# A change to a kernel

A Trainium2 kernel in raw Bass. Each change is traced through the code before it is run; then its result is given, and at the end why.

## The inputs

From the reference program:

~~~python
kernel_name = 'mk_prb_d2_jaxref_r8_587b2d'
~~~

The reference program's inputs, by name, type and shape:

~~~text
L0_attn_query: float32 [4, 1024, 128]
L0_attn_key: float32 [4, 256, 128]
L0_attn_value: float32 [4, 256, 128]
L0_attn_in_proj_weight: float32 [384, 128]
L0_attn_out_proj_weight: float32 [128, 128]
L0_ffn_w_gate: float32 [352, 128]
L0_ffn_w_up: float32 [352, 128]
L0_ffn_w_down: float32 [128, 352]
L1_attn_Wq: float32 [128, 128]
L1_attn_Wk: float32 [128, 128]
L1_attn_Wv: float32 [128, 128]
L1_attn_Wo: float32 [128, 128]
L1_attn_bo: float32 [128]
L1_attn_Wconv: float32 [128, 128, 3]
L1_ffn_gate_w: float32 [128, 8]
L1_ffn_bias: float32 [8]
L1_ffn_up_w: float32 [8, 128, 512]
L1_ffn_up_b: float32 [8, 512]
L1_ffn_down_w: float32 [8, 512, 128]
L1_ffn_down_b: float32 [8, 128]
L1_ffn_sw_up: float32 [128, 512]
L1_ffn_sb_up: float32 [512]
L1_ffn_sw_down: float32 [512, 128]
L1_ffn_sb_down: float32 [128]
~~~

## The kernel

This version passes the check below. Parts that the changes do not touch are left out, as marked.

~~~python
from contextlib import ExitStack
import concourse.bass as bass
from concourse import mybir
ALU = mybir.AluOpType
ACT = mybir.ActivationFunctionType
F32 = mybir.dt.float32
BF16 = mybir.dt.bfloat16
F32R = mybir.dt.float32r
I32 = mybir.dt.int32
U32 = mybir.dt.uint32
AX = mybir.AxisListType
P = 128
B, T, E = 4, 1024, 128
H, D = 16, 8
TILES = B * T // P
CHUNK = 512
CHUNKS = B * T // CHUNK
CT = CHUNK // P
INNER = 352
FPB = 16
STRIDE = 3
KEYS1 = 1 + (T - STRIDE) // STRIDE + 1
EXPERTS, HID = 8, 512
HT = HID // P
GH = 4
GROUPS = H // GH
PARTS = 3
PROWS = 6 * D
KROWS = 2 * PROWS
VW = 32
EPS = 1e-5
LOW0 = -1e30
LOW1 = -1e9
EXPONENT = 0x7F800000
MAGIC = 1.5 * 2.0 ** 22
START = 1
TUNING = [(13, 2800, 300, 2200, 400), (13, 2500, 300, 2200, 200)]
BEHIND = 2
FIXED = 48
# ... lines 40 to 46 stand in the diff
    "attention": """
        scores_ready maxima_done split_steps maxima_turned maxima_copied maxima_stored scores_t_ready
        exp_done unseen_zeroed pv_done v_staged o_copied o_turned inverse_done o_done""",
    "between": """
        o_staged o_turned ot_copied projected x_added stats_done moment_steps root_steps xn_ready
# ... lines 52 to 61 left out
TOPK = 2
SLOT_TILES = (B * T * TOPK - EXPERTS) // CHUNK + EXPERTS
SLOTS = SLOT_TILES * CHUNK
ROW = E + 2
NOWHERE = 1 << 24
HALF = HT * P
BLOCK = 4 * HALF
CUTS = 2 * (EXPERTS + 1)
BATCH_CUTS = CUTS // (B - 1)
BATCH_SENDS = TOPK * TILES // B
# ... lines 72 to 80 stand in the diff
def fp4_scales(eng, x, amax, scale, inverse, step, base, scale_free=None):
    eng.tensor_reduce(amax, x, AX.X, ALU.max, apply_absolute_value=True).then_inc(step, 1)
    eng.wait_ge(step, base + 1)
    if scale_free is not None:
        eng.wait_ge(*scale_free)
    eng.tensor_scalar(scale, amax, 1.0 / 6.0, 1e-12, ALU.mult, ALU.max).then_inc(step, 1)
    eng.wait_ge(step, base + 2)
    eng.reciprocal(amax, scale).then_inc(step, 1)
    eng.wait_ge(step, base + 3)
    eng.tensor_scalar(inverse, amax, 1.0 - 2.0 ** -23, None, ALU.mult).then_inc(step, 1)
    eng.wait_ge(step, base + 4)
def fp4_round(eng, x, v, m, inverse, step, base):
    wide = [x.shape[0], x.shape[1], FPB]
    eng.tensor_tensor(v, x, inverse.unsqueeze(2).broadcast_to(wide), ALU.mult).then_inc(step, 1)
    eng.wait_ge(step, base + 1)
    eng.tensor_scalar(m.bitcast(I32), v.bitcast(I32), EXPONENT, None, ALU.bitwise_and).then_inc(step, 1)
    eng.wait_ge(step, base + 2)
    eng.tensor_scalar(m, m, 1.0, MAGIC, ALU.max, ALU.mult).then_inc(step, 1)
    eng.wait_ge(step, base + 3)
    eng.tensor_tensor(v, v, m, ALU.add).then_inc(step, 1)
    eng.wait_ge(step, base + 4)
# ... lines 102 to 236 stand in the diff
    dve.tensor_tensor(tmp, stats[:, :, 1], stats[:, :, 4], ALU.subtract).then_inc(step, 1)
    dve.tensor_tensor(var, stats[:, :, 2], stats[:, :, 5], ALU.add).then_inc(step, 1)
    dve.wait_ge(step, base + 3)
    dve.tensor_scalar(mean, mean, 0.5, None, ALU.mult).then_inc(step, 1)
    dve.scalar_tensor_tensor(tmp, tmp, 0.25, tmp, ALU.mult, ALU.mult).then_inc(step, 1)
    dve.wait_ge(step, base + 5)
    dve.scalar_tensor_tensor(var, var, 1.0 / (2 * n_half), tmp, ALU.mult, ALU.add).then_inc(step, 1)
# ... lines 244 to 251 left out
K_ROW_PARTS = (0, 0, 0, 1, 1, 2)
Q_ROW_PARTS = ((0, 3), (3, 2), (5, 1))
LOADS = 2 * (len(Q_ROW_PARTS) + 1)
Q_STORES, K_STORES = 16 * PARTS, 16 * len(K_ROW_PARTS)
def store_parts(sp, where, rows, parts, first, count, stored):
    for row, part in enumerate(rows):
        dst = where[:, row, :, :, bass.ds(first, count)].rearrange("g d a t -> g (d a) t")
        sp.dma_start(dst, parts[:, part, :]).then_inc(stored, 16)
def load_operands(sp, sb, dram, layer, keys, b, g):
    loaded = sb["loaded"][g]
    for odd in range(2):
        r0 = PROWS * odd
        for product, n in Q_ROW_PARTS:
            src = dram[f"q{layer}"][2 * g + odd, 0:n, :, :, bass.ds(b * T, T)].rearrange("n d a t -> (n d) a t")
            sp.dma_start(sb["qp"][g][r0 + product * D:r0 + (product + n) * D, odd:GH:2, 0:T], src).then_inc(loaded, 16)
        src = dram[f"k{layer}"][2 * g + odd, :, :, :, bass.ds(b * keys, keys)].rearrange("n d a t -> (n d) a t")
        sp.dma_start(sb["kp"][g][r0:r0 + PROWS, :, 0:keys], src).then_inc(loaded, 16)
def qk_parts(sb):
    spare = sb["o"][:, :, :].rearrange("p a e -> p (a e)").bitcast(BF16)
    each = PARTS * CHUNK
    return [[spare[:, (2 * par + i) * each:(2 * par + i + 1) * each].rearrange("p (r t) -> p r t", r=PARTS)
             for i in range(2)] for par in range(2)]
def store_qk(sp, sb, dram, n, par):
    s = sb["counts"]["project"]
    for i, (where, rows, stored) in enumerate((("q0", range(PARTS), "q_stored"), ("k0", K_ROW_PARTS, "k_stored"))):
# ... lines 277 to 344 stand in the diff
                pe.wait_ge(s["xqt_copied"], START + n)
                for t in range(CT):
                    last = pe.transpose(p_xq[:, t * P:(t + 1) * P], xq[:, t * P:(t + 1) * P], sb["ident"][:, :])
# ... lines 348 to 369 stand in the diff
                act.wait_ge(s["xn_turned"], START + n + 1)
                act.wait_ge(s["v_projected"], START + n)
# ... lines 372 to 407 stand in the diff
            return ctx.enter_context(nc.sbuf_tensor(name, shape, dt))
        def bank(name):
            return ctx.enter_context(nc.psum_tensor(name, [P, 512], F32))
        NB = INNER // FPB
        REST = INNER % P
# ... lines 413 to 416 left out
        am, sc, inv = (tmp(n, [P, 2 * NB]) for n in ("f_am", "f_sc", "f_inv"))
# ... lines 418 to 422 left out
        s = sb["counts"]["ffn"]
        HS = 2 + 4 + 5
        flat = lambda a: a[:, :, :].rearrange("p a b -> p (a b)")
        block = ctx.enter_context(nc.Block())
        @block.sync
        def _(sp):
            store_qk(sp, sb, dram, CHUNKS - 1, 1)
            for par in range(2):
                sp.wait_ge(sb["counts"]["project"][f"q_stored{par}"], START + Q_STORES * CHUNKS // 2)
                sp.wait_ge(sb["counts"]["project"][f"k_stored{par}"], START + K_STORES * CHUNKS // 2)
            sp.wait_ge(sb["later_in"], 16 * sb["later_loads"])
            for g in range(GROUPS):
                sp.wait_ge(s["operand_cleared"], START + g + 1)
                load_operands(sp, sb, dram, 0, T, 0, g)
            slots = dram["slots"].rearrange("(p r) c -> p r c", p=P)
            share = SLOTS // P // 4
            for c in range(4):
                sp.dma_start(slots[:, c * share:(c + 1) * share, :],
                             sb["empty_row"][:, :].unsqueeze(1).broadcast_to([P, share, ROW])).then_inc(sb["later_in"], 16)
        @block.gpsimd
        def _(pool):
            def stage(i):
                pool.wait_ge(s["gate_up_done"], START + 2 * i)
                pool.tensor_copy(xs[:, :], sb["big"][:, bass.ds(i * 2 * P, 2 * P)]).then_inc(s["x_staged"], 1)
# ... lines 447 to 606 left out
        before = []
# ... lines 608 to 634 left out
        for _, entry in sorted(out, key=lambda x: x[0]):
# ... lines 636 to 655 left out
def attention(nc, io, sb, dram, layer):
    geo = Geometry(layer)
    F, S, M = geo.F, geo.S, len(geo.masked)
    v_all = sb[f"v{layer}"]
    mask_s = [sb["mask_s0"][:, :]] if layer == 0 else [sb["mask_s1"][:, r, :] for r in range(STRIDE)]
    with ExitStack() as ctx:
        def tmp(name, shape, dt=F32):
            return ctx.enter_context(nc.sbuf_tensor(f"a{layer}_{name}", shape, dt))
        def sem(name):
            return ctx.enter_context(nc.semaphore(f"a{layer}_{name}"))
# ... lines 666 to 675 left out
        p_st = [ctx.enter_context(nc.psum_tensor(f"a{layer}_pst{i}", [P, 2, 512], F32)) for i in range(2)]
        p_o = ctx.enter_context(nc.psum_tensor(f"a{layer}_po", [P, 512], F32))
        p_turn = ctx.enter_context(nc.psum_tensor(f"a{layer}_pt", [P, 512], F32))
# ... lines 679 to 683 left out
        block = ctx.enter_context(nc.Block())
# ... lines 685 to 843 left out
                                     start=st["first"] and half == 0, stop=st["last"], tile_position=(0, VW * j),
# ... lines 845 to 885 left out
        def _(act):
            def run(b, schedule, last):
                for what, g, k, part in schedule:
# ... lines 889 to 893 left out
                            .then_inc(s["maxima_copied"], 1)
                    if what == "pair":
                        st, local = geo.steps[k], g * S + k
                        if part == 0:
# ... lines 898 to 904 stand in the diff
                            i for i, st in enumerate(geo.steps) if st["c"] == k))
                        act.wait_ge(s["o_turned"], since["o_turned"] + 2 * n + k)
                        act.activation(o_raw[:, :], p_o[:, :], ACT.Copy).then_inc(s["o_copied"], 1)
# ... lines 908 to 910 left out
        def _(dve):
            def fill(b, g, k):
# ... lines 913 to 968 left out
    pool.tensor_copy(sb["rows"][:, :, E:E + 1].bitcast(I32), sb["home"][:, choice, :].unsqueeze(2)).then_inc(p["rows_set"], 1)
    pool.tensor_copy(sb["rows"][:, :, E + 1:E + 2], sb["gates"][:, :, choice].unsqueeze(2)).then_inc(p["rows_set"], 1)
    pool.wait_ge(p["rows_set"], START + 2 * choice + 2)
def between_layers(nc, sb, dram):
    BT = T // P
    KT = -(-KEYS1 // P)
    with ExitStack() as ctx:
        def tmp(name, shape, dt=F32):
            return ctx.enter_context(nc.sbuf_tensor("b_" + name, shape, dt))
        def bank(name):
            return ctx.enter_context(nc.psum_tensor("b_" + name, [P, 512], F32))
        o_st, o_t, xn = tmp("o_st", [P, CHUNK]), tmp("o_t", [P, CHUNK]), tmp("xn", [P, CHUNK])
        xnt = tmp("xnt", [P, T])
        kct, kf, qf, rest = tmp("kct", [P, KEYS1]), tmp("kf", [P, KEYS1]), tmp("qf", [P, CHUNK]), tmp("rest", [P, CHUNK])
        q_parts, k_parts = sb["q1_parts"], sb["k1_parts"]
        stats, mean, var, rstd, mtmp = (tmp("stats", [P, CT, 6]), tmp("mean", [P, CT]), tmp("var", [P, CT]),
                                        tmp("rstd", [P, CT]), tmp("mtmp", [P, CT]))
# ... lines 986 to 990 left out
        upto, ends, base = tmp("upto", [P, EXPERTS, EXPERTS]), tmp("ends", [P, EXPERTS]), tmp("base", [P, EXPERTS])
# ... lines 992 to 994 left out
        p_t, p_y, p_xn, p_q, p_r, p_c, p_k, p_v = (bank(n) for n in "pt py pxn pq pr pc pk pv".split())
# ... lines 996 to 998 left out
        X = sb["x"]
        block = ctx.enter_context(nc.Block())
        def run(eng, chunk, batch=None):
# ... lines 1002 to 1012 left out
            def root(n):
                wait_apart(pool, s["moment_steps"], START + 6 * (n + 1), sb["passed"])
                pool.tensor_scalar(var[:, :], var[:, :], 1.0, EPS, ALU.mult, ALU.add).then_inc(s["root_steps"], 1)
                pool.wait_ge(s["root_steps"], START + 2 * n + 1)
                pool.tensor_tensor(rstd[:, :], var[:, :], sb["minus_half"][:, 0:CT], ALU.pow)\
                    .then_inc(s["root_steps"], 1)
# ... lines 1019 to 1035 left out
        def _(sp):
            store_q1(sp, sb, dram, 0, 0)
            store_q1(sp, sb, dram, 0, 1)
            store_k1(sp, sb, dram, 0)
            sp.wait_ge(s["q_stored"], START + Q_STORES * 2)
            sp.wait_ge(s["k_stored"], START + K_STORES)
            for g in range(GROUPS):
                load_operands(sp, sb, dram, 1, KEYS1, 0, g)
            with sp.Fori(1, B - 1) as b:
                store_q1(sp, sb, dram, b, 0)
                store_q1(sp, sb, dram, b, 1)
                store_k1(sp, sb, dram, b)
            store_q1(sp, sb, dram, B - 1, 0)
# ... lines 1049 to 1056 left out
            def project(n):
                pe.wait_ge(s["ot_copied"], START + n + 1)
                pe.wait_ge(s["x_added"], START + n)
                for t in range(CT):
                    last = pe.matmul(p_y[:, t * P:(t + 1) * P], o_t[:, t * P:(t + 1) * P], sb["wout"][:, :],
                                     start=True, stop=True)
                last.then_inc(s["projected"], 1)
# ... lines 1064 to 1116 left out
        def _(act):
# ... lines 1118 to 1121 left out
            def chunk(following, n, b, c, more=False):
# ... lines 1123 to 1125 left out
                if c == 0:
                    act.wait_ge(s["v_projected"], START + b)
                    act.wait_ge(s["xnt_saved"], START + n)
                    act.wait_ge(s["conv_copied"], START + 2 * b)
                act.activation(xnt[:, c * CHUNK:(c + 1) * CHUNK], p_xn[:, :], ACT.Copy).then_inc(s["xnt_copied"], 1)
                act.activation(sb["rows"][:, bass.ds(n * CT, CT), 0:E], xn[:, :].rearrange("p (t e) -> p t e", e=E),
# ... lines 1132 to 1138 stand in the diff
                act.wait_ge(s["xnt_copied"], START + 2 * b + 2)
                act.activation(kct[:, 0:1], xnt[:, 0:1], ACT.Copy).then_inc(s["conv_copied"], 1)
                act.wait_ge(s["k_projected"], START + b + 1)
                act.wait_ge(s["conv_split"], START + 4 * b)
                act.activation(kf[:, :], p_k[:, 0:KEYS1], ACT.Copy).then_inc(s["k_copied"], 1)
                act.wait_ge(s["v_projected"], START + b + 1)
# ... lines 1145 to 1148 left out
                rows = KEYS1 - full * P
# ... lines 1150 to 1164 left out
                dve.tensor_copy(sb["big"][:, bass.ds(n * CHUNK, CHUNK)],
                                xnt[:, c * CHUNK:(c + 1) * CHUNK]).then_inc(s["xnt_saved"], 1)
# ... lines 1167 to 1238 left out
                dve.tensor_tensor(upto[:, :, :], sb["upto"][:, :, :],
                                  spread[:, :].unsqueeze(1).broadcast_to([P, EXPERTS, EXPERTS]), ALU.mult).then_inc(step, 1)
# ... lines 1241 to 1244 left out
                dve.tensor_tensor(passed_by[:, :, :], sb["firsts"][:, :].unsqueeze(2).broadcast_to([P, SLOT_TILES, EXPERTS]),
                                  ends[:, :].unsqueeze(1).broadcast_to([P, SLOT_TILES, EXPERTS]), ALU.is_ge)\
# ... lines 1247 to 1264 left out
def experts(nc, sb, dram, io, out):
# ... lines 1266 to 1268 left out
    with ExitStack() as ctx:
        def tmp(name, shape, dt=F32):
            return ctx.enter_context(nc.sbuf_tensor("e_" + name, shape, dt))
        def bank(name):
            return ctx.enter_context(nc.psum_tensor("e_" + name, [P, 512], F32))
        UR, RR, HR = 2, 3, 4
        x_parts = [[tmp(f"x{part}{i}", [P, CHUNK], F32R) for part in "ht"] for i in range(2)]
        hidden = [tmp(f"hidden{i}", [P, CHUNK]) for i in range(RR)]
        heads = [tmp(f"heads{i}", [P, CHUNK], F32R) for i in range(HR)]
# ... lines 1278 to 1287 left out
        top, inv = tmp("top", [P, CT]), tmp("inv", [P, CT])
# ... lines 1289 to 1297 left out
        X = sb["x"]
        picked = [sb["rows"][:, :, 0:E], sb["o"][:, :, :]]
        out_view = out.rearrange("b (g p) e -> p (b g) e", p=P)
        block = ctx.enter_context(nc.Block())
# ... lines 1302 to 1370 left out
                pool.tensor_tensor(xc, xc, sb["bo"][:, :].unsqueeze(1).broadcast_to([P, CT, E]), ALU.add)\
# ... lines 1372 to 1440 left out
            def project(n):
                pe.wait_ge(s["ot_copied"], START + n + 1)
                pe.wait_ge(s["x_added"], START + n)
                for t in range(CT):
                    last = pe.matmul(p_a[:, t * P:(t + 1) * P], o_t[:, t * P:(t + 1) * P], sb["wo1"][:, :],
                                     start=True, stop=True)
                last.then_inc(s["projected"], 1)
# ... lines 1448 to 1581 left out
def build(nc, io, out):
    with ExitStack() as ctx:
        sb = {}
        def keep(name, shape, dt=F32):
            sb[name] = ctx.enter_context(nc.sbuf_tensor(name, shape, dt))
# ... lines 1587 to 1589 left out
        for name, n in (("wqkv", 3 * E), ("wout", E), ("wq1", E), ("wk1", E), ("wv1", E), ("wo1", E), ("bo", E),
                        ("gw", EXPERTS), ("gbias", EXPERTS), ("wg", INNER), ("wu", INNER), ("minus_half", TILES),
                        ("ident", P), ("iota8", EXPERTS)):
            keep(name, [P, n])
        keep("mean", [P, TILES])
        keep("rstd", [P, TILES])
        keep("wconv", [P, STRIDE, E])
# ... lines 1597 to 1602 stand in the diff
        keep("home", [P, TOPK, TILES], I32)
        keep("hot", [P, TOPK, TILES, EXPERTS])
        keep("hot_sum", [P, TILES + 1, EXPERTS], BF16)
        keep("gates", [P, TILES, TOPK])
# ... lines 1607 to 1619 left out
        sb["counts"] = {stage: {n: ctx.enter_context(nc.semaphore(f"{stage}_{n}")) for n in names.split()}
# ... lines 1621 to 1623 left out
        sb["later_in"] = ctx.enter_context(nc.semaphore("later_in"))
        dram = {f"{name}{layer}": nc.dram_tensor(f"{name}{layer}_parts", [2 * GROUPS, rows, D, 2, B * n], BF16,
# ... lines 1626 to 1628 left out
        dram["weights"] = nc.dram_tensor("weight_parts", [CUTS, P, 2 * HALF], F32, kind="Internal").ap()
        dram["slots"] = nc.dram_tensor("slot_rows", [SLOTS, ROW], F32, kind="Internal").ap()
        dram["chosen"] = nc.dram_tensor("chosen_rows", [TOPK * B * T, E], F32, kind="Internal").ap()
        with ExitStack() as attentions:
            sb["v0"] = sb["rows"]
            sb["v1"] = attentions.enter_context(nc.sbuf_tensor("v1", [P, B * -(-KEYS1 // P), E], F32))
            sb["qp"] = [attentions.enter_context(nc.sbuf_tensor(f"qp{i}", [KROWS + PARTS, GH, T], BF16)) for i in range(GROUPS)]
            sb["kp"] = [attentions.enter_context(nc.sbuf_tensor(f"kp{i}", [KROWS + PARTS, GH // 2, T], BF16)) for i in range(GROUPS)]
            sb["vh"] = [attentions.enter_context(nc.sbuf_tensor(f"vh{i}", [P, T // P, GH, VW], F32)) for i in range(2)]
# ... lines 1638 to 1645 stand in the diff
            attention(nc, io, sb, dram, 1)
        experts(nc, sb, dram, io, out)
def kernel(**inputs):
    import numpy as np
# ... lines 1650 to 1652 left out
    rows = lambda v: np.ascontiguousarray(np.broadcast_to(v, (P,) + v.shape))
# ... lines 1654 to 1672 left out
    io = {k: nc.dram_tensor("in_" + k, v.shape, mybir.dt.from_np(v.dtype), kind="ExternalInput").ap()
          for k, v in arrays.items()}
# ... lines 1675 to 1678 left out
~~~

## The check

Each version is built for the chip and then run in the instruction-level simulator with its race detector on. The run must end, and the outputs must be finite and agree with the reference within bounds. A version can fail by a data race, a semaphore race, a deadlock, NaN or inf, wrong values, a read of memory that it has not written, or a refusal by the build. The simulator fills memory that was never written with NaN and refuses most reads of bytes that still belong to an earlier tile.

## Change 1, to the kernel above

~~~diff
--- before.py
+++ after.py
@@ -40,7 +40,7 @@
 COUNTS = {
     "project": """
         xn_ready xq_steps xn_turned xnt_copied q_projected k_projected v_projected xq_turned xqt_copied
-        qk_copied heads_done rests_done middles_done tails_done v_copied
+        heads_done rests_done middles_done tails_done v_copied
         q_stored0 q_stored1 k_stored0 k_stored1""",
     "ffn": """
         operand_cleared x_staged gate_up_done silu_done hidden_steps hq_ready hq_turned hqt_copied down_done y_added""",
@@ -72,9 +72,9 @@
 SENDS_EACH = BATCH_SENDS // GROUPS
 WR, XR, YR = 4, 6, 4
 EARLY = 2
-def prime(sp, semaphores):
+def prime(eng, semaphores):
     for semaphore in semaphores.values():
-        sp.sem_inc(semaphore, START)
+        eng.sem_inc(semaphore, START)
 def wait_apart(eng, semaphore, value, passed):
     eng.wait_ge(semaphore, value)
     eng.sem_inc(passed, 1)
@@ -102,135 +102,6 @@
     eng.tensor_tensor(v, v, m, ALU.subtract).then_inc(step, 1)
 def fp4_rescale(eng, v, scale, out):
     return eng.tensor_tensor(out, v, scale.unsqueeze(2).broadcast_to([v.shape[0], v.shape[1], FPB]), ALU.mult)
-def prepare_weights(nc, io, sb, dram):
-    with ExitStack() as ctx:
-        def tmp(name, shape, dt=F32):
-            return ctx.enter_context(nc.sbuf_tensor(name, shape, dt))
-        def sem(name):
-            return ctx.enter_context(nc.semaphore(name))
-        NB = (6 * P + INNER) // FPB
-        wn = tmp("wn", [P, NB, FPB])
-        wv = tmp("wv", [P, NB, FPB])
-        wm = tmp("wm", [P, NB, FPB])
-        wam = tmp("wam", [P, NB])
-        wsc = tmp("wsc", [P, NB])
-        winv = tmp("winv", [P, NB])
-        gt = [ctx.enter_context(nc.psum_tensor(f"wt_psum{i}", [P, 512], F32)) for i in range(3)]
-        stats, var, mtmp = tmp("n_stats", [P, TILES, 6]), tmp("n_var", [P, TILES]), tmp("n_tmp", [P, TILES])
-        w_zero, w_in, x_in, qkv_in = sem("w_zero"), sem("w_in"), [sem(f"x_in{b}") for b in range(B)], sem("qkv_in")
-        stats_done, moment_steps, root_steps = sem("stats_done"), sem("moment_steps"), sem("root_steps")
-        built, shaped, w_step, w_turned = sem("built"), sem("shaped"), sem("w_step"), sem("w_turned")
-        BUILT, SHAPED = 14, 3 + STRIDE + 2 + 5
-        flat = wn[:, :, :].rearrange("p a b -> p (a b)")
-        FULL = INNER // P * P
-        REST = INNER - FULL
-        block = ctx.enter_context(nc.Block())
-        @block.sync
-        def _(sp):
-            for counts in sb["counts"].values():
-                prime(sp, counts)
-            x_view = io["x"].rearrange("b (g p) e -> p (b g) e", p=P)
-            for b in range(B):
-                tiles = slice(b * T // P, (b + 1) * T // P)
-                sp.dma_start(sb["x"][:, tiles, :], x_view[:, tiles, :]).then_inc(x_in[b], 16)
-            sp.wait_ge(w_zero, 1)
-            for n, w in enumerate((io["w_gate"], io["w_up"])):
-                for t in range(3):
-                    rows = min(P, INNER - t * P)
-                    sp.dma_start(flat[0:rows, (3 * n + t) * P:(3 * n + t + 1) * P],
-                                 w[t * P:t * P + rows, :]).then_inc(w_in, 16)
-            sp.dma_start(flat[:, 6 * P:6 * P + INNER], io["w_down"]).then_inc(w_in, 16)
-            sp.dma_start(sb["wqkv"][:, :], io["wqkv"]).then_inc(qkv_in, 16)
-            loads = [(sb["wout"][:, :], io["wout"]),
-                     (sb["wq1"][:, :], io["wq1"]), (sb["wk1"][:, :], io["wk1"]), (sb["wv1"][:, :], io["wv1"]),
-                     (sb["wo1"][:, :], io["wo1"]), (sb["wconv"][:, :, :], io["wconv"]),
-                     (sb["gw"][:, :], io["gate_w"]), (sb["gbias"][:, :], io["gate_bias"]),
-                     (sb["bo"][:, :], io["bo"])]
-            for dst, src in loads:
-                sp.dma_start(dst, src).then_inc(sb["later_in"], 16)
-            sb["later_loads"] = len(loads)
-            sp.wait_ge(qkv_in, 16)
-        @block.gpsimd
-        def _(pool):
-            pool.memset(sb["ident"][:, :], 0.0).then_inc(built, 1)
-            pool.memset(sb["identb"][:, :], 0.0).then_inc(built, 1)
-            pool.memset(sb["mask_s0"][:, :], 0.0).then_inc(built, 1)
-            pool.memset(sb["mask_s1"][:, :, :], 0.0).then_inc(built, 1)
-            pool.memset(sb["minus_half"][:, :], -0.5).then_inc(built, 1)
-            for n in range(2):
-                pool.memset(sb["vh"][n][:, :, :, :], 0.0).then_inc(built, 1)
-            pool.iota(sb["iota8i"][:, :], [[1, EXPERTS]], base=0, channel_multiplier=0).then_inc(built, 1)
-            pool.iota(sb["home"][:, :, :], [[B * T, TOPK], [P, TILES]], base=0, channel_multiplier=1).then_inc(built, 1)
-            pool.iota(sb["firsts_i"][:, :], [[CHUNK, SLOT_TILES]], base=0, channel_multiplier=0).then_inc(built, 1)
-            pool.memset(sb["earlier"][:, :], 1.0).then_inc(built, 1)
-            pool.memset(sb["ones"][:, :], 1.0).then_inc(built, 1)
-            pool.memset(sb["upto"][:, :, :], 1.0).then_inc(built, 1)
-            pool.memset(sb["empty_row"][:, :], 0.0).then_inc(built, 1)
-            pool.wait_ge(built, BUILT)
-            for name in ("ident", "identb"):
-                pool.affine_select(out=sb[name][:, :], in_=sb[name][:, :], compare_op=ALU.not_equal, fill=1.0,
-                                   base=0, pattern=[[-1, P]], channel_multiplier=1).then_inc(shaped, 1)
-            pool.affine_select(out=sb["mask_s0"][:, :], in_=sb["mask_s0"][:, :], compare_op=ALU.is_ge, fill=LOW0,
-                               base=0, pattern=[[-1, P]], channel_multiplier=1).then_inc(shaped, 1)
-            for r in range(STRIDE):
-                m = sb["mask_s1"][:, r, :]
-                pool.affine_select(out=m, in_=m, compare_op=ALU.is_ge, fill=LOW1, base=r,
-                                   pattern=[[-STRIDE, m.shape[1]]], channel_multiplier=1).then_inc(shaped, 1)
-            for n in range(2):
-                pool.memset(sb["vh"][n][:, :, :, D:D + 1], 1.0).then_inc(shaped, 1)
-            pool.tensor_copy(sb["iota8"][:, :], sb["iota8i"][:, :]).then_inc(shaped, 1)
-            pool.tensor_copy(sb["firsts"][:, :], sb["firsts_i"][:, :]).then_inc(shaped, 1)
-            pool.memset(sb["empty_row"][:, E:E + 1].bitcast(I32), NOWHERE).then_inc(shaped, 1)
-            pool.affine_select(out=sb["earlier"][:, :], in_=sb["earlier"][:, :], compare_op=ALU.is_ge, fill=0.0,
-                               base=-1, pattern=[[1, P]], channel_multiplier=-1).then_inc(shaped, 1)
-            pool.affine_select(out=sb["upto"][:, :, :], in_=sb["upto"][:, :, :], compare_op=ALU.is_ge, fill=0.0,
-                               base=0, pattern=[[1, EXPERTS], [-1, EXPERTS]], channel_multiplier=0).then_inc(shaped, 1)
-            pool.wait_ge(shaped, SHAPED)
-            for s in range(GROUPS):
-                pool.memset(sb["kp"][s][KROWS:KROWS + PARTS, :, :], 1.0).then_inc(shaped, 1)
-                pool.wait_ge(shaped, SHAPED + s + 1)
-            pool.wait_ge(moment_steps, 6)
-            pool.tensor_scalar(var[:, :], var[:, :], 1.0, EPS, ALU.mult, ALU.add).then_inc(root_steps, 1)
-            pool.wait_ge(root_steps, 1)
-            pool.tensor_tensor(sb["rstd"][:, :], var[:, :], sb["minus_half"][:, 0:TILES], ALU.pow).then_inc(root_steps, 1)
-        @block.vector
-        def _(dve):
-            dve.memset(flat, 0.0).then_inc(w_zero, 1)
-            for g in range(TILES):
-                if g % (T // P) == 0:
-                    dve.wait_ge(x_in[g // (T // P)], 16)
-                dve.bn_stats(stats[:, g, :], sb["x"][:, g, :]).then_inc(stats_done, 1)
-            dve.wait_ge(stats_done, TILES)
-            moments(dve, stats, sb["mean"][:, :], var[:, :], mtmp[:, :], moment_steps, 0)
-            dve.wait_ge(w_in, 16 * 7)
-            fp4_scales(dve, wn[:, :, :], wam[:, :], wsc[:, :], winv[:, :], w_step, 0)
-            fp4_round(dve, wn[:, :, :], wv[:, :, :], wm[:, :, :], winv[:, :], w_step, 4)
-            dve.wait_ge(w_step, 9)
-            fp4_rescale(dve, wv[:, :, :], wsc[:, :], wn[:, :, :]).then_inc(w_step, 1)
-        @block.tensor
-        def _(pe):
-            pe.wait_ge(shaped, 2)
-            pe.wait_ge(w_step, 10)
-            for n in range(2):
-                for t in range(3):
-                    last = pe.transpose(gt[n][:, t * P:(t + 1) * P], flat[:, (3 * n + t) * P:(3 * n + t + 1) * P],
-                                        sb["ident"][:, :])
-                last.then_inc(w_turned, 1)
-            for t in range(3):
-                cols = min(P, INNER - t * P)
-                last = pe.transpose(gt[2][0:cols, t * P:(t + 1) * P],
-                                    flat[:, 6 * P + t * P:6 * P + t * P + cols], sb["ident"][:, :])
-            last.then_inc(w_turned, 1)
-        @block.scalar
-        def _(act):
-            act.wait_ge(w_turned, 1)
-            act.activation(sb["wg"][:, :], gt[0][:, 0:INNER], ACT.Copy)
-            act.wait_ge(w_turned, 2)
-            act.activation(sb["wu"][:, :], gt[1][:, 0:INNER], ACT.Copy)
-            act.wait_ge(w_turned, 3)
-            act.activation(sb["wd"][:, 0:2, :], gt[2][:, 0:FULL].rearrange("p (t n) -> p t n", n=P),
-                           ACT.Copy)
-            act.activation(sb["wd"][0:REST, 2, :], gt[2][0:REST, FULL:FULL + P], ACT.Copy)
 def moments(dve, stats, mean, var, tmp, step, base):
     n_half = P // 2
     dve.tensor_tensor(mean, stats[:, :, 1], stats[:, :, 4], ALU.add).then_inc(step, 1)
@@ -277,68 +148,155 @@
         sp.wait_ge(s["middles_done"], START + 2 * n + i + 1)
         sp.wait_ge(s["tails_done"], START + 2 * n + i + 1)
         store_parts(sp, dram[where], rows, qk_parts(sb)[par][i], n * CHUNK, CHUNK, s[f"{stored}{par}"])
-def normalise_project(nc, sb, dram):
+def first_projection(nc, io, sb, dram):
     with ExitStack() as ctx:
         def tmp(name, shape, dt=F32):
             return ctx.enter_context(nc.sbuf_tensor(name, shape, dt))
+        def sem(name):
+            return ctx.enter_context(nc.semaphore(name))
         def bank(name):
             return ctx.enter_context(nc.psum_tensor(name, [P, 512], F32))
+        WB = (6 * P + INNER) // FPB
+        wn, wv, wm = (tmp(n, [P, WB, FPB]) for n in ("wn", "wv", "wm"))
+        wam, wsc, winv = (tmp(n, [P, WB]) for n in ("wam", "wsc", "winv"))
+        stats, var, mtmp = tmp("n_stats", [P, TILES, 6]), tmp("n_var", [P, TILES]), tmp("n_tmp", [P, TILES])
         NB = CHUNK // FPB
-        xn, xv, xm, xq = (tmp(n, [P, CHUNK]) for n in ("n_xn", "n_v", "n_m", "n_xq"))
+        xn = [tmp(f"n_xn{i}", [P, CHUNK]) for i in range(2)]
+        xv, xm, xq = (tmp(n, [P, CHUNK]) for n in ("n_v", "n_m", "n_xq"))
         am, sc, inv = (tmp(n, [P, NB]) for n in ("n_am", "n_sc", "n_inv"))
         xnt = tmp("n_xnt", [P, CHUNK])
-        qk = [tmp(f"n_qk{i}", [P, CHUNK]) for i in range(2)]
-        rest = [tmp(f"n_rest{i}", [P, CHUNK]) for i in range(2)]
         parts = qk_parts(sb)
-        p_xn, p_xq, p_v = bank("n_pxn"), bank("n_pxq"), bank("n_pv")
-        p_qk = [bank("n_pq"), bank("n_pk")]
+        p_xn, p_xq, p_v, p_w = bank("n_pxn"), bank("n_pxq"), bank("n_pv"), bank("n_pw")
+        p_qk = [[bank(f"n_p{name}{par}") for name in "qk"] for par in range(2)]
+        w_zero, w_in, x_in, qkv_in = sem("w_zero"), sem("w_in"), [sem(f"x_in{b}") for b in range(B)], sem("qkv_in")
+        stats_done, moment_steps, root_steps = sem("stats_done"), sem("moment_steps"), sem("root_steps")
+        built, shaped, w_step, w_turned = sem("built"), sem("shaped"), sem("w_step"), sem("w_turned")
+        BUILT, SHAPED = 15, 4 + STRIDE + 2 + 5
+        SQUARE = 3
+        flat = wn[:, :, :].rearrange("p a b -> p (a b)")
+        FULL = INNER // P * P
+        REST = INNER - FULL
+        FIRST = T // P
         s = sb["counts"]["project"]
         blocks = lambda a: a[:, :].rearrange("p (a b) -> p a b", b=FPB)
         X = sb["x"]
         block = ctx.enter_context(nc.Block())
+        @block.sync
+        def _(sp):
+            x_view = io["x"].rearrange("b (g p) e -> p (b g) e", p=P)
+            for b in range(B):
+                tiles = slice(b * T // P, (b + 1) * T // P)
+                sp.dma_start(X[:, tiles, :], x_view[:, tiles, :]).then_inc(x_in[b], 16)
+                if b == 0:
+                    sp.dma_start(sb["wqkv"][:, :], io["wqkv"]).then_inc(qkv_in, 16)
+            loads = [(sb["wout"][:, :], io["wout"]),
+                     (sb["wq1"][:, :], io["wq1"]), (sb["wk1"][:, :], io["wk1"]), (sb["wv1"][:, :], io["wv1"]),
+                     (sb["wo1"][:, :], io["wo1"]), (sb["wconv"][:, :, :], io["wconv"]),
+                     (sb["gw"][:, :], io["gate_w"]), (sb["gbias"][:, :], io["gate_bias"]),
+                     (sb["bo"][:, :], io["bo"])]
+            for dst, src in loads:
+                sp.dma_start(dst, src).then_inc(sb["later_in"], 16)
+            sb["later_loads"] = len(loads)
+            for n in range(CHUNKS - 1):
+                store_qk(sp, sb, dram, n, n % 2)
+        @block.gpsimd
+        def _(pool):
+            def root(tiles, done):
+                pool.wait_ge(moment_steps, 6 * (done + 1))
+                pool.tensor_scalar(var[:, tiles], var[:, tiles], 1.0, EPS, ALU.mult, ALU.add).then_inc(root_steps, 1)
+                pool.wait_ge(root_steps, 2 * done + 1)
+                pool.tensor_tensor(sb["rstd"][:, tiles], var[:, tiles], sb["minus_half"][:, tiles], ALU.pow)\
+                    .then_inc(root_steps, 1)
+            squares = (("ident", 1.0), ("identb", 1.0), ("minus_identb", -1.0))
+            for name, _ in squares:
+                pool.memset(sb[name][:, :], 0.0).then_inc(built, 1)
+            pool.memset(sb["minus_half"][:, :], -0.5).then_inc(built, 1)
+            pool.wait_ge(built, 4)
+            for name, one in squares:
+                pool.affine_select(out=sb[name][:, :], in_=sb[name][:, :], compare_op=ALU.not_equal, fill=one,
+                                   base=0, pattern=[[-1, P]], channel_multiplier=1).then_inc(shaped, 1)
+            root(slice(0, FIRST), 0)
+            pool.memset(sb["mask_s0"][:, :], 0.0).then_inc(built, 1)
+            pool.memset(sb["mask_s1"][:, :, :], 0.0).then_inc(built, 1)
+            pool.memset(sb["earlier"][:, :], 1.0).then_inc(built, 1)
+            pool.memset(sb["ones"][:, :], 1.0).then_inc(built, 1)
+            pool.memset(sb["upto"][:, :, :], 1.0).then_inc(built, 1)
+            pool.memset(sb["empty_row"][:, :], 0.0).then_inc(built, 1)
+            root(slice(FIRST, TILES), 1)
+            for n in range(2):
+                pool.memset(sb["vh"][n][:, :, :, :], 0.0).then_inc(built, 1)
+            pool.iota(sb["iota8i"][:, :], [[1, EXPERTS]], base=0, channel_multiplier=0).then_inc(built, 1)
+            pool.iota(sb["home"][:, :, :], [[B * T, TOPK], [P, TILES]], base=0, channel_multiplier=1).then_inc(built, 1)
+            pool.iota(sb["firsts_i"][:, :], [[CHUNK, SLOT_TILES]], base=0, channel_multiplier=0).then_inc(built, 1)
+            pool.wait_ge(built, BUILT)
+            pool.affine_select(out=sb["mask_s0"][:, :], in_=sb["mask_s0"][:, :], compare_op=ALU.is_ge, fill=LOW0,
+                               base=0, pattern=[[-1, P]], channel_multiplier=1).then_inc(shaped, 1)
+            for r in range(STRIDE):
+                m = sb["mask_s1"][:, r, :]
+                pool.affine_select(out=m, in_=m, compare_op=ALU.is_ge, fill=LOW1, base=r,
+                                   pattern=[[-STRIDE, m.shape[1]]], channel_multiplier=1).then_inc(shaped, 1)
+            for n in range(2):
+                pool.memset(sb["vh"][n][:, :, :, D:D + 1], 1.0).then_inc(shaped, 1)
+            pool.tensor_copy(sb["iota8"][:, :], sb["iota8i"][:, :]).then_inc(shaped, 1)
+            pool.tensor_copy(sb["firsts"][:, :], sb["firsts_i"][:, :]).then_inc(shaped, 1)
+            pool.memset(sb["empty_row"][:, E:E + 1].bitcast(I32), NOWHERE).then_inc(shaped, 1)
+            pool.affine_select(out=sb["earlier"][:, :], in_=sb["earlier"][:, :], compare_op=ALU.is_ge, fill=0.0,
+                               base=-1, pattern=[[1, P]], channel_multiplier=-1).then_inc(shaped, 1)
+            pool.affine_select(out=sb["upto"][:, :, :], in_=sb["upto"][:, :, :], compare_op=ALU.is_ge, fill=0.0,
+                               base=0, pattern=[[1, EXPERTS], [-1, EXPERTS]], channel_multiplier=0).then_inc(shaped, 1)
+            pool.wait_ge(shaped, SHAPED)
+            for g in range(GROUPS):
+                pool.memset(sb["kp"][g][KROWS:KROWS + PARTS, :, :], 1.0).then_inc(shaped, 1)
+                pool.wait_ge(shaped, SHAPED + g + 1)
         @block.vector
         def _(dve):
-            with dve.Fori(0, CHUNKS) as n:
-                dve.wait_ge(s["xn_turned"], START + n)
+            def statistics(first, last, done):
+                for g in range(first, last):
+                    if g % (T // P) == 0:
+                        dve.wait_ge(x_in[g // (T // P)], 16)
+                    dve.bn_stats(stats[:, g, :], X[:, g, :]).then_inc(stats_done, 1)
+                dve.wait_ge(stats_done, last)
+                moments(dve, stats[:, first:last, :], sb["mean"][:, first:last], var[:, first:last], mtmp[:, first:last],
+                        moment_steps, 6 * done)
+            def normalise(n):
+                if n == 0:
+                    dve.wait_ge(root_steps, 2)
+                if n == FIRST // CT:
+                    dve.wait_ge(root_steps, 4)
+                    dve.wait_ge(moment_steps, 12)
+                if n >= 2:
+                    dve.wait_ge(s["xn_turned"], START + n - 1)
                 for t in range(CT):
-                    dve.tensor_scalar(xn[:, t * P:(t + 1) * P], X[:, bass.ds(n * CT + t, 1), :],
-                                      sb["mean"][:, bass.ds(n * CT + t, 1)], sb["rstd"][:, bass.ds(n * CT + t, 1)],
-                                      ALU.subtract, ALU.mult).then_inc(s["xn_ready"], 1)
+                    g = n * CT + t
+                    dve.tensor_scalar(xn[n % 2][:, t * P:(t + 1) * P], X[:, g, :], sb["mean"][:, g:g + 1],
+                                      sb["rstd"][:, g:g + 1], ALU.subtract, ALU.mult).then_inc(s["xn_ready"], 1)
+            dve.memset(flat, 0.0).then_inc(w_zero, 1)
+            statistics(0, FIRST, 0)
+            dve.wait_ge(moment_steps, 6)
+            normalise(0)
+            statistics(FIRST, TILES, 1)
+            for n in range(CHUNKS):
+                if n + 1 < CHUNKS:
+                    normalise(n + 1)
+                x = blocks(xn[n % 2])
                 dve.wait_ge(s["xn_ready"], START + (n + 1) * CT)
-                fp4_scales(dve, blocks(xn), am[:, :], sc[:, :], inv[:, :], s["xq_steps"], START + n * 10)
-                fp4_round(dve, blocks(xn), blocks(xv), blocks(xm), inv[:, :], s["xq_steps"], START + n * 10 + 4)
+                fp4_scales(dve, x, am[:, :], sc[:, :], inv[:, :], s["xq_steps"], START + n * 10)
+                fp4_round(dve, x, blocks(xv), blocks(xm), inv[:, :], s["xq_steps"], START + n * 10 + 4)
                 dve.wait_ge(s["xq_steps"], START + n * 10 + 9)
                 dve.wait_ge(s["xq_turned"], START + n)
                 fp4_rescale(dve, blocks(xv), sc[:, :], blocks(xq)).then_inc(s["xq_steps"], 1)
-        @block.gpsimd
-        def _(pool):
-            with pool.Fori(0, CHUNKS // 2) as pair:
-                for par in range(2):
-                    n = 2 * pair + par
-                    for i in range(2):
-                        pool.wait_ge(s["qk_copied"], START + 2 * n + i + 1)
-                        pool.wait_ge(s["heads_done"], START + 2 * n + i + 1)
-                        pool.wait_ge(s["tails_done"], START + 2 * n)
-                        pool.tensor_tensor(rest[i][:, :], qk[i][:, :], parts[par][i][:, 0, :], ALU.subtract)\
-                            .then_inc(s["rests_done"], 1)
-                    for i in range(2):
-                        pool.wait_ge(s["rests_done"], START + 2 * n + i + 1)
-                        pool.wait_ge(s["middles_done"], START + 2 * n + i + 1)
-                        pool.tensor_tensor(parts[par][i][:, 2, :], rest[i][:, :], parts[par][i][:, 1, :], ALU.subtract)\
-                            .then_inc(s["tails_done"], 1)
-        @block.sync
-        def _(sp):
-            with sp.Fori(0, CHUNKS // 2 - 1) as pair:
-                for par in range(2):
-                    store_qk(sp, sb, dram, 2 * pair + par, par)
-            store_qk(sp, sb, dram, CHUNKS - 2, 0)
+            dve.wait_ge(w_in, 16 * 7)
+            fp4_scales(dve, wn[:, :, :], wam[:, :], wsc[:, :], winv[:, :], w_step, 0)
+            fp4_round(dve, wn[:, :, :], wv[:, :, :], wm[:, :, :], winv[:, :], w_step, 4)
+            dve.wait_ge(w_step, 9)
+            fp4_rescale(dve, wv[:, :, :], wsc[:, :], wn[:, :, :]).then_inc(w_step, 1)
         @block.tensor
         def _(pe):
             def turn_xn(n):
                 pe.wait_ge(s["xn_ready"], START + (n + 1) * CT)
                 pe.wait_ge(s["xnt_copied"], START + n)
                 for t in range(CT):
-                    last = pe.transpose(p_xn[:, t * P:(t + 1) * P], xn[:, t * P:(t + 1) * P], sb["ident"][:, :])
+                    last = pe.transpose(p_xn[:, t * P:(t + 1) * P], xn[n % 2][:, t * P:(t + 1) * P], sb["ident"][:, :])
                 last.then_inc(s["xn_turned"], 1)
             def turn_xq(n):
                 pe.wait_ge(s["xq_steps"], START + (n + 1) * 10)
@@ -348,22 +306,50 @@
                 last.then_inc(s["xq_turned"], 1)
             def project(n):
                 pe.wait_ge(s["xnt_copied"], START + n + 1)
+                if n >= 2:
+                    pe.wait_ge(s["tails_done"], START + 2 * (n - 1))
                 for i, done in enumerate(("q_projected", "k_projected")):
-                    pe.wait_ge(s["heads_done"], START + 2 * n)
-                    pe.matmul(p_qk[i][:, :], sb["wqkv"][:, i * E:(i + 1) * E], xnt[:, :],
-                              start=True, stop=True).then_inc(s[done], 1)
+                    pe.matmul(p_qk[n % 2][i][:, :], sb["wqkv"][:, i * E:(i + 1) * E], xnt[:, :],
+                              start=True, stop=True, skip_group_check=True).then_inc(s[done], 1)
+            def project_v(n):
                 pe.wait_ge(s["v_copied"], START + n)
                 for t in range(CT):
                     last = pe.matmul(p_v[:, t * P:(t + 1) * P], xnt[:, t * P:(t + 1) * P],
                                      sb["wqkv"][:, 2 * E:3 * E], start=True, stop=True)
                 last.then_inc(s["v_projected"], 1)
-            turn_xn(0)
-            project(0)
-            with pe.Fori(1, CHUNKS) as n:
-                turn_xn(n)
-                turn_xq(n - 1)
-                project(n)
-            turn_xq(CHUNKS - 1)
+            def take_off(n, part, copied):
+                for i in range(2):
+                    pe.wait_ge(s[copied], START + 2 * n + i + 1)
+                    pe.matmul(p_qk[n % 2][i][:, :], sb["minus_identb"][:, :], parts[n % 2][i][:, part, :],
+                              start=False, stop=True, skip_group_check=True).then_inc(s["rests_done"], 1)
+            for counts in sb["counts"].values():
+                prime(pe, counts)
+            pe.wait_ge(shaped, SQUARE)
+            pe.wait_ge(qkv_in, 16)
+            for n in range(CHUNKS + 1):
+                if n < CHUNKS:
+                    turn_xn(n)
+                if n:
+                    take_off(n - 1, 0, "heads_done")
+                if n < CHUNKS:
+                    project(n)
+                if n:
+                    take_off(n - 1, 1, "middles_done")
+                    turn_xq(n - 1)
+                if n < CHUNKS:
+                    project_v(n)
+            pe.wait_ge(w_step, 10)
+            pe.wait_ge(s["v_copied"], START + CHUNKS)
+            for n, turned in enumerate((p_xn, p_v)):
+                for t in range(3):
+                    last = pe.transpose(turned[:, t * P:(t + 1) * P], flat[:, (3 * n + t) * P:(3 * n + t + 1) * P],
+                                        sb["ident"][:, :])
+                last.then_inc(w_turned, 1)
+            for t in range(3):
+                cols = min(P, INNER - t * P)
+                last = pe.transpose(p_w[0:cols, t * P:(t + 1) * P],
+                                    flat[:, 6 * P + t * P:6 * P + t * P + cols], sb["ident"][:, :])
+            last.then_inc(w_turned, 1)
         @block.scalar
         def _(act):
             def copy_xn(n):
@@ -372,36 +358,49 @@
                 act.activation(xnt[:, :], p_xn[:, :], ACT.Copy).then_inc(s["xnt_copied"], 1)
             def copy_xq(n):
                 act.wait_ge(s["xq_turned"], START + n + 1)
-                act.activation(sb["big"][:, bass.ds(n * CHUNK, CHUNK)], p_xq[:, :], ACT.Copy)\
+                act.activation(sb["big"][:, n * CHUNK:(n + 1) * CHUNK], p_xq[:, :], ACT.Copy)\
                     .then_inc(s["xqt_copied"], 1)
-            def project(pair, par):
-                n = 2 * pair + par
-                for i, (done, stored, count, scale) in enumerate((("q_projected", "q_stored", Q_STORES, D ** -0.5),
-                                                                  ("k_projected", "k_stored", K_STORES, 1.0))):
+            def copy_v(n):
+                act.wait_ge(s["v_projected"], START + n + 1)
+                act.activation(sb["v0"][:, n * CT:(n + 1) * CT, 0:E],
+                               p_v[:, :].rearrange("p (t f) -> p t f", f=P), ACT.Copy).then_inc(s["v_copied"], 1)
+            def heads(n):
+                for i, (done, stored, count) in enumerate((("q_projected", "q_stored", Q_STORES),
+                                                           ("k_projected", "k_stored", K_STORES))):
                     act.wait_ge(s[done], START + n + 1)
-                    act.wait_ge(s["rests_done"], START + 2 * n)
-                    act.activation(qk[i][:, :], p_qk[i][:, :], ACT.Copy, scale=scale).then_inc(s["qk_copied"], 1)
-                    act.wait_ge(s[f"{stored}{par}"], START + count * pair)
-                    act.activation(parts[par][i][:, 0, :], p_qk[i][:, :], ACT.Copy, scale=scale)\
-                        .then_inc(s["heads_done"], 1)
-                act.wait_ge(s["v_projected"], START + n + 1)
-                act.activation(sb["v0"][:, bass.ds(n * CT, CT), 0:E],
-                               p_v[:, :].rearrange("p (t f) -> p t f", f=P), ACT.Copy).then_inc(s["v_copied"], 1)
+                    act.wait_ge(s[f"{stored}{n % 2}"], START + count * (n // 2))
+                    act.activation(parts[n % 2][i][:, 0, :], p_qk[n % 2][i][:, :], ACT.Copy).then_inc(s["heads_done"], 1)
+            def rest(n, part, copied):
                 for i in range(2):
-                    act.wait_ge(s["rests_done"], START + 2 * n + i + 1)
-                    act.activation(parts[par][i][:, 1, :], rest[i][:, :], ACT.Copy).then_inc(s["middles_done"], 1)
-            copy_xn(0)
-            project(0, 0)
-            copy_xn(1)
-            copy_xq(0)
-            project(0, 1)
-            with act.Fori(1, CHUNKS // 2) as pair:
-                for par in range(2):
-                    n = 2 * pair + par
+                    act.wait_ge(s["rests_done"], START + 4 * n + 2 * (part - 1) + i + 1)
+                    act.activation(parts[n % 2][i][:, part, :], p_qk[n % 2][i][:, :], ACT.Copy).then_inc(s[copied], 1)
+            act.wait_ge(w_zero, 1)
+            for n, w in enumerate((io["w_gate"], io["w_up"])):
+                for t in range(3):
+                    rows = min(P, INNER - t * P)
+                    act.dma_start(flat[0:rows, (3 * n + t) * P:(3 * n + t + 1) * P],
+                                  w[t * P:t * P + rows, :]).then_inc(w_in, 16)
+            act.dma_start(flat[:, 6 * P:6 * P + INNER], io["w_down"]).then_inc(w_in, 16)
+            for n in range(CHUNKS + 1):
+                if n < CHUNKS:
                     copy_xn(n)
+                if n:
+                    rest(n - 1, 1, "middles_done")
+                if n < CHUNKS:
+                    heads(n)
+                if n:
+                    rest(n - 1, 2, "tails_done")
                     copy_xq(n - 1)
-                    project(pair, par)
-            copy_xq(CHUNKS - 1)
+                if n < CHUNKS:
+                    copy_v(n)
+            act.wait_ge(w_turned, 1)
+            act.activation(sb["wg"][:, :], p_xn[:, 0:INNER], ACT.Copy)
+            act.wait_ge(w_turned, 2)
+            act.activation(sb["wu"][:, :], p_v[:, 0:INNER], ACT.Copy)
+            act.wait_ge(w_turned, 3)
+            act.activation(sb["wd"][:, 0:2, :], p_w[:, 0:FULL].rearrange("p (t n) -> p t n", n=P),
+                           ACT.Copy)
+            act.activation(sb["wd"][0:REST, 2, :], p_w[0:REST, FULL:FULL + P], ACT.Copy)
 def quantised_ffn(nc, sb, dram):
     with ExitStack() as ctx:
         def tmp(name, shape, dt=F32):
@@ -898,7 +897,7 @@
                             act.wait_ge(s["pv_done"], since["pv_done"] + b * GROUPS * S + max(0, local - RING + 1))
                         act.wait_ge(s["scores_t_ready"], since["scores_t_ready"] + 2 * (b * GROUPS * S + local) + part + 1)
                         act.activation(probs[local % RING][0:st["rows"], 2 * part:2 * part + 2, st["off"]:CHUNK],
-                                       p_st[part][0:st["rows"], :, st["off"]:CHUNK], ACT.Exp)\
+                                       p_st[part][0:st["rows"], :, st["off"]:CHUNK], ACT.Exp, scale=D ** -0.5)\
                             .then_inc(s["exp_done"], 1)
                     if what == "end":
                         act.wait_ge(s["pv_done"], since["pv_done"] + S * n + 1 + max(
@@ -1132,7 +1131,7 @@
                                ACT.Copy).then_inc(s["rows_kept"], 1)
                 act.wait_ge(s["q_projected"], START + n + 1)
                 act.wait_ge(s["split_steps"], START + 4 * n)
-                act.activation(qf[:, :], p_q[:, :], ACT.Copy, scale=D ** -0.5).then_inc(s["q_copied"], 1)
+                act.activation(qf[:, :], p_q[:, :], ACT.Copy).then_inc(s["q_copied"], 1)
             def batch(b):
                 act.wait_ge(s["conv_done"], START + b + 1)
                 act.activation(kct[:, 1:KEYS1], p_c[:, 0:KEYS1 - 1], ACT.Copy).then_inc(s["conv_copied"], 1)
@@ -1597,6 +1596,7 @@
         keep("wd", [P, 3, P])
         keep("iota8i", [P, EXPERTS], I32)
         keep("identb", [P, P], BF16)
+        keep("minus_identb", [P, P], BF16)
         keep("mask_s0", [P, P], BF16)
         keep("mask_s1", [P, STRIDE, P // STRIDE + 2], BF16)
         keep("rows", [P, TILES, ROW])
@@ -1638,8 +1638,7 @@
             sb["q1_parts"] = [attentions.enter_context(nc.sbuf_tensor(f"q1_kept{i}", [P, PARTS, CHUNK], BF16))
                               for i in range(2)]
             sb["k1_parts"] = attentions.enter_context(nc.sbuf_tensor("k1_kept", [P, PARTS, KEYS1], BF16))
-            prepare_weights(nc, io, sb, dram)
-            normalise_project(nc, sb, dram)
+            first_projection(nc, io, sb, dram)
             quantised_ffn(nc, sb, dram)
             attention(nc, io, sb, dram, 0)
             between_layers(nc, sb, dram)
~~~

### Trace

1. Hunks in order.
- COUNTS: `qk_copied` dropped from "project".
- `prime` takes any engine.
- `prepare_weights` removed; its work merges with `normalise_project` into `first_projection`, one Block.
- New block: `xn` doubled; `qk`, `rest` removed; banks `p_xn p_xq p_v p_w` plus four `p_qk`; statistics split at `FIRST` = 8; priming moves to PE; weight loads move to ACT; q/k remainders are formed in PSUM by `take_off` with `minus_identb`; loops unrolled.
- Attention Exp gains `scale=D ** -0.5`; the `qf` copy and the `heads` copy lose it.
- `keep("minus_identb", [P, P], BF16)`; `build` calls `first_projection`.

2. Space. PSUM: 4 + 4 = 8 banks, exactly the limit. SBUF: `wn wv wm` are 1120 × 4 B each, 13440 B, now live beside six 2 KiB tiles, with `qk` and `rest` (8 KiB) gone. The total cannot be formed, since lines 1587 to 1619 are partly left out.

3. Priming. Before, `prime(sp, counts)` ran in an earlier Block than any use of those counts. Now `prime(pe, counts)` adds 1 to every count inside the Block in which other engines already wait on and increment the "project" counts. Question: can a wait be met by a different increment than the one meant?

4. `xn_ready` by hand. DVE path to its first increment: `memset(flat)`, `x_in[0]`, `stats_done`, `moments`, `moment_steps` 6, `root_steps` 2, then four `.then_inc(s["xn_ready"], 1)`. Pool's path to `root_steps` 2 waits on `built` 4, `moment_steps` 6 and `root_steps` 1. None of these is a primed count, and none is incremented by PE. The prime of `xn_ready` is therefore unordered with the DVE increments.

5. DVE continues with `statistics(8, 32, 1)`, then trip n = 0: `normalise(1)` has no wait (n ≠ 0, n ≠ 2, n < 2) and adds four more increments. Then `dve.wait_ge(s["xn_ready"], START + 4)` = 5. Value 5 is reached either by prime + increments 1 to 4, or by increments 1 to 5 without the prime. DVE has seen nothing from PE here: its first PE-dependent wait is `xq_turned >= START + 0`, after `fp4_round`. Two different sets of increments can meet this wait. In time PE primes long before the x load lands, so the values stay right, but no line fixes that order.

6. `xq_steps`, same trip. `fp4_scales` with base 1: first increment, `wait_ge(step, 2)`. That value is met by prime + 1, or with a late prime DVE stalls until it lands. That wait has a single meeting set, but it comes after the wait in step 5, which it cannot repair.

7. Other first waits. PE's `xn_ready >= 5` follows its own prime; with the prime counted, 5 means four DVE writes. ACT `xn_turned >= 2`, then `v_projected >= 1`: met by the prime only, as the first `project_v` needs `xnt_copied` 2. `q_stored0 >= 1`: met by the prime, since stores need `tails_done`. SP `middles_done >= 2`: ACT increments follow PE work that follows the prime. These close through PE's program order.

8. Constants. `built`: 3 squares + `minus_half` = 4, six memsets = 10, two `vh` = 12, three iotas = 15 = BUILT. `shaped`: 3 + 1 + 3 + 2 + 5 = 14 = 4 + 3 + 2 + 5. `pe.wait_ge(shaped, 3)` covers `ident`, `identb` and `minus_identb`, the first three increments. `moments` gives 6 increments, so root 0 waits 6 and root 1 waits 12. `normalise(2)` (FIRST // CT = 2) waits `root_steps` 4 and `moment_steps` 12 before tiles 8 and up. `w_in` has 6 + 1 DMAs = 112.

9. `xn[n % 2]` reuse. `normalise(2)` overwrites `xn[0]`: `xn_turned >= 2` means turn 0 finished. `normalise(7)` waits 7, meaning turns 0 to 5. DVE's own reads of chunk n−2 ended at the `xq_steps` base + 5 wait of the previous trip. Both readers are covered.

10. `xnt` and `p_xn`. `copy_xn(n)` waits `v_projected >= 1 + n`: `project_v(n-1)` done, and it follows `project(n-1)` on PE. The Trainium skill, "PSUM — Partial Sum Buffer", states that matmuls start and complete in program order. `turn_xn(n)` waits `xnt_copied >= 1 + n`.

11. `p_qk` accumulation, n = 0: `project` start=True writes all 512 columns and sets the bits. ACT heads i = 0 after `q_projected` 2. `take_off(0, 0)` waits `heads_done` 2, 3 and adds −head; `rests_done` becomes 2, 3. `rest(0, 1)` waits 2, 3. `take_off(0, 1)` waits `middles_done` 2, 3, giving 4, 5; `rest(0, 2)` waits 1 + 2 + i + 1 = 4, 5. For n = 7: waits 30, 31, 32, 33, and the total is 1 + 32 = 33. `project(2)` waits `tails_done >= 3`, both tails of chunk 0. No other start=True touches the bank in between. Both `take_off` operands are bf16, (−I)ᵀ @ head = −head. The Trainium skill does not say what `skip_group_check` waives.

12. `parts` reuse. `heads(2)` waits `q_stored0 >= 1 + 48`, all three stores of chunk 0, and `k_stored0 >= 1 + 96`. PE's read of part 0 is covered by ACT's earlier `rests_done` waits. SP stores chunks 0 to 6 and the ffn block stores chunk 7 with par 1, as before.

13. Deadlock, trip 1. PE: `turn_xn(1)`, take_off needs heads(0) from ACT trip 0, `project(1)` needs `copy_xn(1)`, which needs `project_v(0)` from PE trip 0. `rest(0,1)` then releases `take_off(0,1)`, and `turn_xq(0)` needs `xq_steps` 11. DVE needs only `xn_turned` from earlier trips. The chain advances.

14. Weight tail. Transposes overwrite `p_xn` and `p_v` after `v_copied >= 9`. That covers `p_v` directly. For `p_xn`, PE already waited `xnt_copied >= 9` in `project(7)`. `p_w` is fresh. `flat` is zeroed before the ACT DMAs (`w_zero`). `wqkv` is now guarded by `pe.wait_ge(qkv_in, 16)`.

15. Scale. Scores, stored maxima and masks are now all unscaled, and exp(scale·(s − max)) is the same softmax. The lines forming the maxima are left out.

16. Weighing. Counts, banks and buffer reuse close. The open fault is structural on every schedule: the prime of `xn_ready` on PE has no ordering with DVE's increments or its wait for 5, which two sets can meet. The riskiest data access, the PSUM read between `take_off` steps, is closed by the `rests_done` waits. A pass would need the detector to accept the timing. The forecast is a semaphore race, with a pass as the next most likely.

Verdict before the run: it fails with a semaphore race (chance of passing: 36 in 100).

### Result

The version failed with a semaphore race.

~~~text
SemaphoreRace: DVE (I-289) waits for semaphore $125 project_xn_ready >= 5, which can be met by PE (I-510) (incremented it to 1) and also by DVE (I-284) (incremented it to 6), DVE (I-285) (incremented it to 7), DVE (I-286) (incremented it to 8), DVE (I-287) (incremented it to 9): on hardware the wait may pass after either.
~~~

## Trying a fix

Steps 4 to 6 found it: I-510 is PE's prime of `xn_ready`, I-289 is DVE's wait for 5, and I-284 to I-287 are `normalise(1)`. DVE must see the primes of `xn_ready` and `xq_steps` before its first increment of either, since it alone increments them afterwards.

~~~diff
--- before.py
+++ after.py
@@ -274,4 +274,6 @@
             statistics(0, FIRST, 0)
             dve.wait_ge(moment_steps, 6)
+            for count in ("xn_ready", "xq_steps"):
+                dve.wait_ge(s[count], START)
             normalise(0)
             statistics(FIRST, TILES, 1)
~~~

At each new wait only PE's prime can supply the value 1, because DVE's own increments follow. Then 5 in `xn_ready` always means the prime plus four writes, and later increments follow the counted ones. PE primes before any wait, so no deadlock is added; semaphores and space stay unchanged. ACT and SP already follow PE's primes through data waits. What remains is a fault hidden behind this first message, perhaps in the PSUM accumulation or the left-out maxima. Chance of passing: 85 in 100.

The patched version passed the check.

The run confirms that the new waits remove the race and that the merged block, its PSUM accumulation and its space pass; no chip run was made. The patch removes the reported race by a real order and keeps every part of the change; by the code it repairs no value, since a late prime harmed none. "DVE must see the primes of `xn_ready` and `xq_steps`" is false for `xq_steps`: `xq_steps >= 2` already needs the prime, so that wait is extra order. Neither wait was tested alone. Priming both counts on DVE is another place.

## Why change 1 failed

The rule: for a wait for at least a count, an increment that the wait did not count is safe when it is ordered after the wait, or after the increments that the wait counted. Here the wait for 5 counted the prime and the four increments of `normalise(0)`. The increments of `normalise(1)` come before the wait and were not ordered after the prime, so they raced; in the patched version they still come before the wait, but after everything that it counted. Before the change, `prime(sp, counts)` ran in the Block of `prepare_weights`, ahead of the Block that used the count.

By the code, only the checker objects: a late prime lowers the count, so the wait needs five DVE increments rather than four and cannot pass earlier. A chip run with a late prime was not run.

The trace in hindsight. Steps 4 and 5 decided it, naming the semaphore, the value 5 and both meeting sets.

Step 5, "its first PE-dependent wait is `xq_turned >= START + 0`", is false: `xq_steps >= 2` in `fp4_scales` comes earlier and needs the prime after one DVE increment. It still follows the racing wait.

Step 13, "DVE needs only `xn_turned` from earlier trips", is false: DVE also waits for `xq_turned >= START + n`, which is 2 in trip 1 and needs `turn_xq(0)`.

Step 5's timing of the prime was a guess; the message shows PE incrementing to 1. Step 5's "so the values stay right" rests them on an early prime, which is false: by the code they stay right with a late one too. Step 1's "weight loads move to ACT" is too broad: only `w_gate`, `w_up` and `w_down` move, while `wqkv` and the loads counted by `later_in` stay on SP.

Steps 2 and 15 rested on left-out lines. The patched version leaves space and scaling as the change set them and passes, so the space fits and the outputs stay within bounds. Step 11 left `skip_group_check` open; the patched version keeps it in both matmuls and passes, which settles it for the simulator only.

To carry over. When a change merges Blocks so that a semaphore's starting `sem_inc` runs on one engine in the same Block as its users, take each wait on that count and ask whether increments not ordered after it can reach the value without the prime. If they can, and the waiting engine does not already follow the prime, those that the wait does not count must be ordered after the prime and the other increments that the wait counts, for example by an earlier wait for the prime alone. If they cannot, as with `xq_steps >= 2`, the wait itself supplies the order.
